# Two routed expert feed-forwards around a chunked gated recurrent attention layer

A Trainium2 kernel in raw Bass, and a series of changes to it. Each change is traced through the code, then its result is given.

The kernel holds 16 tiles of 128 tokens in `X` and runs `ffn(0)`, a recurrent layer over 4 blocks of 4 chunks, and `ffn(1)`. In each feed-forward, tokens are normalised, routed, scattered into expert slots in DRAM by Pool's indirect DMAs, multiplied by their expert's weights block by block, and gathered back. In the recurrent layer the PE projects, attends and transposes through shared PSUM banks, ACT evaluates the exponentials and tanh gates, the DVE keeps the state and the gating, and Pool computes the head norms. Every engine runs its own fixed instruction list, and counting semaphores order them: a bank such as `TR` is passed on by `tr_full` and `tr_free`, whose expected counts `tr_at` derives from a list of uses. `CREDIT` memsets give the reuse semaphores their first increment.

## The inputs

The reference program's inputs, by name, type and shape:

~~~text
L0_attn_x: float32 [4, 512, 128]
L0_attn_ln_g: float32 [128]
L0_attn_ln_b: float32 [128]
L0_attn_mh_g: float32 [8, 64]
L0_attn_mh_b: float32 [8, 64]
L0_attn_W_up_l: float32 [256, 128]
L0_attn_b_up_l: float32 [256]
L0_attn_W_up_r: float32 [512, 128]
L0_attn_b_up_r: float32 [512]
L0_attn_W_down: float32 [128, 512]
L0_attn_b_down: float32 [128]
L0_attn_conv_w: float32 [4]
L0_attn_conv_b: float32 []
L0_attn_W_skip: float32 [512, 256]
L0_attn_b_skip: float32 [512]
L0_attn_W_i: float32 [8, 256]
L0_attn_b_i: float32 [8]
L0_attn_W_f: float32 [8, 256]
L0_attn_b_f: float32 [8]
L0_attn_W_o: float32 [512, 256]
L0_attn_b_o: float32 [512]
L0_attn_W_q: float32 [512, 256]
L0_attn_b_q: float32 [512]
L0_attn_W_k: float32 [512, 256]
L0_attn_b_k: float32 [512]
L0_attn_W_v: float32 [512, 256]
L0_attn_b_v: float32 [512]
L0_ffn_w_router: float32 [128, 8]
L0_ffn_w1: float32 [8, 128, 512]
L0_ffn_b1: float32 [8, 512]
L0_ffn_w2: float32 [8, 512, 128]
L0_ffn_b2: float32 [8, 128]
~~~

## The kernel

This version passes the check below. Parts that the changes do not touch are left out, as marked.

~~~python
from contextlib import ExitStack
import concourse.bass as bass
from concourse import mybir
F32 = mybir.dt.float32
BF16 = mybir.dt.bfloat16
I32 = mybir.dt.int32
U32 = mybir.dt.uint32
ALU = mybir.AluOpType
ACT = mybir.ActivationFunctionType
AX_X = mybir.AxisListType.X
P = 128
D = 128
NT = 16
NB = 4
NC = 4
S = NC * P
NE = 8
F = 512
FC = F // P
NBLK = NT + NE - 1
W1C = F + FC
SLOT = D + 1
RING = 4
H = 8
HD = 64
HID = H * HD
NP_ = H // 2
CAP = 15.0
NEG = -1.0e30
CONST = {}
# ... lines 31 to 35 left out
NCONST = _at
COL = {"g": 0, "b": 1, "bshift": 2, "bul": 10, "bq": 12, "bk": 16, "bif": 20}
NCOL = 21
ROW = {"bv": 0, "bo": 512, "br": 1024, "bsk": 1536, "mhb": 2048, "mhg": 2560, "bdown": 3072, "cw": 3200, "cb": 3204}
NROW = 3205
# ... lines 41 to 43 left out
    def did(self, ins):
        ins.then_inc(self.sem, 1)
        self.n += 1
    def do(self, ins):
        self.did(ins)
        self.eng.wait_ge(self.sem, self.base + self.n)
    def settle(self):
        self.eng.wait_ge(self.sem, self.base + self.n)
    def loop(self, i, per):
        self.before = self.base + self.n
        self.base, self.n, self.per = self.before + i * per, 0, per
    def looped(self, count):
        assert self.n == self.per, (self.n, self.per)
        self.base, self.n = self.before + count * self.per, 0
def macaron(nc, x, consts, colpack, rowpack, w_router, w1, w2, b2, wul, wult, wurt, wqt, wkt, wskt, wvt, wot,
# ... lines 59 to 61 left out
    slots = [nc.dram_tensor(f"slots_{f}", [NBLK * P, SLOT], F32, kind="Internal").ap() for f in range(2)]
    by_token = [nc.dram_tensor(f"by_token_{f}", [NT * P + NBLK * P, D], F32, kind="Internal").ap() for f in range(2)]
    with ExitStack() as ctx:
        def sb(name, shape, dt=F32):
            return ctx.enter_context(nc.sbuf_tensor(name, shape, dt))
        def sem(name):
            return ctx.enter_context(nc.semaphore(name))
        bank = [ctx.enter_context(nc.psum_tensor(f"bank{i}", [P, 512], F32)) for i in range(8)]
        X = sb("X", [P, NT, D])
        K = sb("K", [P, NCONST])
        COLS = sb("COLS", [P, NCOL])
        ROWS = sb("ROWS", [P, NROW])
# ... lines 74 to 76 left out
        WR = sb("WR", [P, NE])
        WUL = sb("WUL", [P, 2, D])
        WULT = sb("WULT", [P, 3 + 256])
        WCT = sb("WCT", [P, 256])
        WURT = sb("WURT", [P, HID])
        WQT = sb("WQT", [P, 2, HID])
        WKT = sb("WKT", [P, 2, HID])
        WSKT = sb("WSKT", [P, 2, HID])
        WVT = sb("WVT", [P, 2, HID])
        WOT = sb("WOT", [P, 2, HID])
        WVF = sb("WVF", [P, HID])
        WOF = sb("WOF", [P, HID])
        WIFT = sb("WIFT", [P, 2, 40])
        WDT = sb("WDT", [P, FC, D])
        HBX = sb("HBX", [P, 2])
        BSH = sb("BSH", [P, 2, 4])
        IDB = sb("IDB", [P, P], BF16)
        MASKB = sb("MASKB", [P, 512], BF16)
        BULB = sb("BULB", [P, 2, P])
        BIAS3 = sb("BIAS3", [65, 4 * HID], BF16)
        BMID = sb("BMID", [1, 4 * HID], BF16)
        ONES3 = sb("ONES3", [65, P], BF16)
        SEL3 = sb("SEL3", [72, H * P], BF16)
        def const(name):
            a, w = CONST[name]
            return K[:, a:a + w]
        def row(name, w):
            return ROWS[:, ROW[name]:ROW[name] + w]
# ... lines 105 to 107 left out
        XN = sb("XN", [P, NT, SLOT])
        XNT = sb("XNT", [P, 4, 512])
        ST = sb("ST", [P, NT, 6])
        LNA = sb("LNA", [P, 8, NT])
        LG = sb("LG", [P, NT, NE])
        EX = sb("EX", [P, NT, NE])
        OH = sb("OH", [P, NT, NE])
        RT = sb("RT", [P, 8, NT])
        TOTE = sb("TOTE", [P, NE, NT])
        INCL = sb("INCL", [P, NE, NT])
        RK = sb("RK", [P, NT, NE])
        CMP = sb("CMP", [P, NE, NT])
        EB = sb("EB", [P, 8, NE])
        BE = sb("BE", [P, 24, NE])
        EIDF = sb("EIDF", [P, 24])
        EID = sb("EID", [P, 24], I32)
        POS = sb("POS", [P, NT], U32)
        MHALF = sb("MHALF", [P, NT])
        XB = sb("XB", [P, RING, SLOT])
        IDX = sb("IDX", [P, RING], U32)
        XBT = sb("XBT", [P, 2, P])
        W1R = sb("W1R", [P, 2, W1C])
        HT = sb("HT", [P, 2, FC, P])
        YB = sb("YB", [P, RING, D])
        QKT = sb("QKT", [P, 8, 512])
        QT, KT = QKT[:, 0:4, :], QKT[:, 4:8, :]
        FILL = QKT[:, :, :].rearrange("p a n -> p (a n)")[:, 0:NBLK * SLOT].rearrange("p (k w) -> p k w", w=SLOT)
        YG = QT.rearrange("p a (t d) -> p (a t) d", d=D)
        ZB = sb("ZB", [P, 4, D])
        UB = sb("UB", [P, 4, D])
        SA = sb("SA", [P, 4, 6])
        LA = sb("LA", [P, 12, 4])
        XT = sb("XT", [P, 512])
        YH = XNT[:, 0:2, :]
        TH = XNT[:, 2:4, :]
        XC = sb("XC", [P, 2, 512])
        TIF = sb("TIF", [40, 512])
        F15 = sb("F15", [H, 512])
        FS = sb("FS", [H, 512])
        GT = sb("GT", [96, 512])
        MM = sb("MM", [H, 512])
        MMID = sb("MMID", [H, 512], BF16)
        M3 = sb("M3", [72, 512], BF16)
        MIN = sb("MIN", [H, NC + 1])
        G3 = sb("G3", [H, NC])
        G3M = sb("G3M", [H, NC, NP_])
        AC = sb("AC", [P, NC, H])
        E12 = sb("E12", [P, NC, 2, H])
        DEC = sb("DEC", [P, NC, NP_])
        KW = sb("KW", [P, H, HD])
        VX = sb("VX", [P, H, HD + 1])
        RTH = sb("RTH", [P, HID])
        xn_flat = XN[:, :, :].rearrange("p t w -> p (t w)")
        OT = xn_flat[:, 0:2 * HID].rearrange("p (i n) -> p i n", i=2)
        GR = xn_flat[:, 2 * HID:4 * HID].rearrange("p (i n) -> p i n", i=2)
        SK = HT[:, :, :, :].rearrange("p i c t -> p i (c t)")
        DT = WVT[:, :, :].rearrange("p i (m t) -> p i m t", t=P)
        PT = WOT[:, :, :].rearrange("p i (m t) -> p i m t", t=P)
        w1r_flat = W1R[:, :, :].rearrange("p i n -> p (i n)")
        H2 = w1r_flat[:, 0:HID].rearrange("p (h d) -> p h d", h=H)
        SQ = w1r_flat[:, HID:2 * HID].rearrange("p (h d) -> p h d", h=H)
        CS = sb("CS", [P, NP_, HD + 1])
        HN = sb("HN", [P, H, HD + 1])
        DN = sb("DN", [P, 2, H])
        HS = sb("HS", [P, 4, H])
        OUT = sb("OUT", [P, HID])
        OUTT = sb("OUTT", [P, FC, P])
        CREDIT = sb("CREDIT", [1, 9])
        x_loaded, consts_loaded, cols_loaded = sem("x_loaded"), sem("consts_loaded"), sem("cols_loaded")
        ffn_loaded, attn_loaded = sem("ffn_loaded"), sem("attn_loaded")
        fill_made, slots_filled, out_stored = sem("fill_made"), sem("slots_filled"), sem("out_stored")
        dve_step, pool_step = sem("dve_step"), sem("pool_step")
        def per_ffn(name):
            return [sem(f"{name}_{f}") for f in range(2)]
        def per_ffn_ring(name, n=RING):
            return [[sem(f"{name}_{f}_{i}") for i in range(n)] for f in range(2)]
# ... lines 184 to 191 left out
        y_full, y_ready, y_sent = per_ffn("y_full"), per_ffn("y_ready"), per_ffn_ring("y_sent")
        y_loaded, ffn_done = per_ffn_ring("y_loaded"), per_ffn("ffn_done")
        folds_ready, fold_full, fold_copied = sem("folds_ready"), sem("fold_full"), sem("fold_copied")
        attn_consts, bias_hi, bias_rest, bias_mid = (sem("attn_consts"), sem("bias_hi"), sem("bias_rest"),
                                                     sem("bias_mid"))
        a_var, a_rstd, z_ready, u_ready = sem("a_var"), sem("a_rstd"), sem("z_ready"), sem("u_ready")
        a_var2, a_rstd2, ubd_ready = sem("a_var2"), sem("a_rstd2"), sem("ubd_ready")
        pj_full, pj_free = sem("pj_full"), [sem(f"pj_free_{i}") for i in range(2)]
# ... lines 200 to 206 left out
        PJ = bank[0:2]
        TR, DM = bank[2], bank[3]
        SB = bank[4:6]
        NB_ = bank[6:8]
        NPJ = 12 + 4 * NC
        TR_USES = ["g", "k0", "o-1", "d-1", "u0", "k1", "u1", "k2", "o0", "d0", "u2", "k3", "o1", "d1", "o2", "d2"]
        NTR = len(TR_USES)
        def pj_use(c, what):
            return 12 + 4 * c + "vors".index(what)
        def pj_read_at(b, u):
            return pj_free[u % 2], b * (NPJ // 2) + u // 2 + 2
        def tr_at(b, use):
            last = use in ("o3", "d3")
            n = TR_USES.index(use[0] + "-1" if last else use) + 1
            if isinstance(b, int) and (use in ("g", "k0") and b == 0 or last and b == NB - 1):
                return b * NTR + n if b == 0 else (b + 1) * NTR + n - 4
            return (b + last) * NTR + n - 2
        def tr_read_at(b, use):
            return tr_free, tr_at(b, use) + 1
        def tr_full_at(b, use):
            return tr_full, tr_at(b, use)
        block = ctx.enter_context(nc.Block())
# ... lines 229 to 236 left out
        TAIL = NBLK // RING * RING
        @block.sync
        def _(sp):
            for q in range(4):
                sp.dma_start(X[:, 4 * q:4 * q + 4, :], x_v[:, 4 * q:4 * q + 4, :]).then_inc(x_loaded, 16)
            sp.dma_start(K[:, :], consts).then_inc(consts_loaded, 16)
            sp.dma_start(WR[:, :], w_router).then_inc(consts_loaded, 16)
            sp.dma_start(COLS[:, :], colpack).then_inc(cols_loaded, 16)
            sp.dma_start(ROWS[:, :], rowpack.partition_broadcast(P)).then_inc(cols_loaded, 16)
            sp.wait_ge(fill_made, 1)
            for f in range(2):
                sp.dma_start(slots[f].rearrange("(k p) w -> p k w", p=P), FILL).then_inc(slots_filled, 16)
            sp.dma_start(W1[:, :, :], w1).then_inc(ffn_loaded, 16)
            sp.dma_start(W2[:, :, :, :], w2).then_inc(ffn_loaded, 16)
            sp.dma_start(B2[:, :, :], b2.partition_broadcast(P)).then_inc(ffn_loaded, 16)
            for f in range(2):
                def load_block(k, j):
                    sp.dma_start(XB[:, j, :], slots[f][bass.ds(k * P, P), :]).then_inc(xb_loaded[f][j], 16)
                def turn(k, j, n, first):
                    if isinstance(k, int) and k + RING >= NBLK:
                        return
                    sp.wait_ge(xbt_full[f], k + 1)
                    sp.wait_ge(idx_copied[f], k + 1)
                    load_block(k + RING, j)
                sp.wait_ge(scattered[f], 16 * NT)
                for j in range(RING):
                    load_block(j, j)
# ... lines 264 to 268 left out
                for j in range(RING):
                    sp.wait_ge(y_sent[f][j], 16 * len(range(j, NBLK, RING)))
                for q in range(4):
                    sp.dma_start(YG[:, 4 * q:4 * q + 4, :], by_token[f][512 * q:512 * (q + 1), :]
                                 .rearrange("(t p) d -> p t d", p=P)).then_inc(y_loaded[f][q], 16)
            for g in range(4):
                sp.wait_ge(ffn_done[1], 4 * g + 4)
                sp.dma_start(out_v[:, 4 * g:4 * g + 4, :], X[:, 4 * g:4 * g + 4, :]).then_inc(out_stored, 16)
            sp.wait_ge(out_stored, 64)
        @block.gpsimd
        def _(pool):
            g = nc.gpsimd
            step = Steps(pool, pool_step)
            step.did(g.memset(MHALF[:, :], -0.5))
            step.did(g.memset(FILL, 0.0))
            pool.wait_ge(consts_loaded, 32)
            step.settle()
            g.tensor_copy(FILL[:, :, D], const("fill")).then_inc(fill_made, 1)
            def ffn(f):
                pool.wait_ge(var_ready[f], 1)
                g.tensor_tensor(LNA[:, 5, :], LNA[:, 4, :], MHALF[:, :], ALU.pow).then_inc(rstd_ready[f], 1)
                step.do(g.tensor_copy(XN[:, :, D], const("token")))
                pool.wait_ge(slots_filled, 32)
                pool.wait_ge(pos_ready[f], 1)
                for t in range(NT):
                    g.indirect_dma_start(out=slots[f], out_offset=bass.IndirectOffsetOnAxis(ap=POS[:, t:t + 1], axis=0),
                                         in_=XN[:, t, :], in_offset=None).then_inc(scattered[f], 16)
                if f == 0:
                    rows = ROWS[0:1, 0:4 * HID]
                    pool.wait_ge(bias_hi, 1)
                    g.tensor_tensor(rows, rows, BIAS3[0:1, :], ALU.subtract).then_inc(bias_rest, 1)
                    pool.wait_ge(bias_mid, 1)
                    g.tensor_tensor(rows, rows, BMID[:, :], ALU.subtract).then_inc(bias_rest, 1)
                for k in range(NBLK):
                    j = k % RING
                    pool.wait_ge(y_ready[f], k + 1)
                    g.indirect_dma_start(out=by_token[f],
                                         out_offset=bass.IndirectOffsetOnAxis(ap=IDX[:, j:j + 1], axis=0),
                                         in_=YB[:, j, :], in_offset=None).then_inc(y_sent[f][j], 16)
            def norms(b):
                pool.wait_ge(a_var, b + 1)
                g.tensor_tensor(LA[:, 5, :], LA[:, 4, :], MHALF[:, 0:4], ALU.pow).then_inc(a_rstd, 1)
                pool.wait_ge(a_var2, b + 1)
                g.tensor_tensor(LA[:, 8, :], LA[:, 7, :], MHALF[:, 0:4], ALU.pow).then_inc(a_rstd2, 1)
                pool.wait_ge(z_ready, b + 1)
                g.tensor_tensor(UB[:, :, :], UB[:, :, :],
                                row("bdown", D).unsqueeze(1).to_broadcast([P, 4, D]), ALU.add).then_inc(ubd_ready, 1)
            def head_norm(b, c):
                n = b * NC + c
                pool.wait_ge(hvar_ready, n + 1)
                step.do(g.tensor_tensor(HS[:, 3, :], HS[:, 2, :], MHALF[:, 0:H], ALU.pow))
                step.do(g.tensor_tensor(H2[:, :, :], H2[:, :, :],
                                        HS[:, 3, :].unsqueeze(2).to_broadcast([P, H, HD]), ALU.mult))
                step.do(g.tensor_tensor(H2[:, :, :], H2[:, :, :],
                                        row("mhg", HID).rearrange("p (h d) -> p h d", h=H), ALU.mult))
                pool.wait_ge(*pj_read_at(b, pj_use(c, "s")))
                g.tensor_tensor(H2[:, :, :].rearrange("p h d -> p (h d)"), H2[:, :, :].rearrange("p h d -> p (h d)"),
                                SK[:, c % 2, :], ALU.add).then_inc(hn_ready, 1)
            def sequence(b, last):
                head_norm(b, 0)
                if not last:
                    norms(b + 1)
                for c in range(1, NC):
                    head_norm(b, c)
            ffn(0)
            pool.wait_ge(cols_loaded, 32)
            norms(0)
            with pool.Fori(0, NB - 1) as b:
# ... lines 337 to 342 left out
        def _(act):
# ... lines 344 to 348 left out
            def ffn(f):
                for q in range(4):
                    act.wait_ge(xt_full[f], q + 1)
                    a.activation(XNT[:, q, :], bank[q % 2][:, :], ACT.Copy).then_inc(xt_copied[f], 1)
                act.wait_ge(shifted[f], 1)
                a.activation(EX[:, :, :], EX[:, :, :], ACT.Exp).then_inc(exp_ready[f], 1)
                if f == 0:
                    for i, dst in enumerate((WVF, WOF)):
                        act.wait_ge(fold_full, 2 * i + 1)
                        a.activation(dst[:, :], bank[4 + 2 * i][:, :], ACT.Copy).then_inc(fold_copied, 1)
                    rows = ROWS[0:1, 0:4 * HID]
                    act.wait_ge(attn_consts, 1)
                    a.activation(BIAS3[0:1, :], rows, ACT.Copy).then_inc(bias_hi, 1)
                    act.wait_ge(bias_rest, 1)
                    a.activation(BMID[:, :], rows, ACT.Copy).then_inc(bias_mid, 1)
                    act.wait_ge(bias_mid, 1)
                    a.activation(BIAS3[32:33, :], BMID[:, :], ACT.Copy)
                    act.wait_ge(bias_rest, 2)
                    a.activation(BIAS3[64:65, :], rows, ACT.Copy).then_inc(bias_hi, 1)
                def x_block(k, j):
                    act.wait_ge(xbt_full[f], k + 1)
                    a.activation(XBT[:, j % 2, :], bank[j % 2][:, 0:P], ACT.Copy).then_inc(xbt_copied[f], 1)
                def relu(k, j):
                    act.wait_ge(h_full[f], 2 * k + 1)
                    for c in range(2):
                        ins = a.activation(HT[:, j % 2, c, :], bank[2 + j % 2][:, c * P:(c + 1) * P], ACT.Relu,
                                           bias=W1R[:, j % 2, F + c:F + c + 1])
                    ins.then_inc(relu_act[f], 1)
                def turn(k, j, n, first):
                    if not (isinstance(k, int) and k + 2 >= NBLK):
                        x_block(k + 2, (j + 2) % RING)
                    if not (isinstance(k, int) and k + 1 >= NBLK):
                        relu(k + 1, (j + 1) % RING)
                x_block(0, 0)
                x_block(1, 1)
                relu(0, 0)
                over_blocks(act, turn)
            def head_in(b):
                act.wait_ge(pj_full, b * NPJ + 1)
                a.activation(XT[:, :], PJ[0][:, :], ACT.Identity, scale=col("g"), bias=col("b")).then_inc(pj_free[0], 1)
            def head_silu(b):
                act.wait_ge(xc_ready, b + 1)
                for j in range(2):
                    act.wait_ge(pj_full, b * NPJ + 2 + j)
                    a.activation(YH[:, j, :], PJ[(1 + j) % 2][:, :], ACT.Identity, scale=0.5,
                                 bias=HBX[:, j:j + 1]).then_inc(pj_free[(1 + j) % 2], 1)
                act.wait_ge(*pj_read_at(b, 1))
                act.wait_ge(*pj_read_at(b, 2))
                a.activation(TH, YH, ACT.Tanh).then_inc(tanh_ready, 1)
            def head_gates(b):
                act.wait_ge(pj_full, b * NPJ + 4)
                a.activation(TIF[0:H, :], PJ[1][0:H, :], ACT.Tanh, scale=1.0 / CAP, bias=col("bif", 0, 0, H))
                a.activation(TIF[32:32 + H, :], PJ[1][32:32 + H, :], ACT.Tanh, scale=1.0 / CAP,
                             bias=col("bif", 0, 32, 32 + H)).then_inc(pj_free[1], 1)
            def head_qk(b):
                for m in range(8):
                    act.wait_ge(pj_full, b * NPJ + 5 + m)
                    a.activation(QKT[:, m, :], PJ[m % 2][:, :], ACT.Identity, bias=col("bq", m))\
                     .then_inc(pj_free[m % 2], 1)
                act.wait_ge(*tr_full_at(b, "g"))
                cols = TR[:, 0:NC * 96].rearrange("p (c q r) -> p c q r", c=NC, q=3)
                a.activation(AC[:, :, :], cols[:, :, 0, 0:H], ACT.Copy)
                a.activation(E12[:, :, :, :], cols[:, :, 1:3, 0:H], ACT.Exp)
                a.activation(DEC[:, :, :], TR[:, 384:384 + NC * NP_].rearrange("p (c m) -> p c m", c=NC), ACT.Exp)\
                    .then_inc(tr_free, 1)
                act.wait_ge(*tr_read_at(b, "g"))
            def take(b, c):
                act.wait_ge(pj_full, b * NPJ + pj_use(c, "v") + 1)
                a.activation(VX[:, :, 0:HD], PJ[0][:, :].rearrange("p (h d) -> p h d", h=H), ACT.Copy)\
                    .then_inc(pj_free[0], 1)
                act.wait_ge(pj_full, b * NPJ + pj_use(c, "o") + 1)
                a.activation(OT[:, c % 2, :], PJ[1][:, :], ACT.Tanh, scale=0.5).then_inc(pj_free[1], 1)
                act.wait_ge(pj_full, b * NPJ + pj_use(c, "r") + 1)
                a.activation(RTH[:, :], PJ[0][:, :], ACT.Tanh, scale=0.5).then_inc(rth_ready, 1)
                act.wait_ge(pj_full, b * NPJ + pj_use(c, "s") + 1)
                if not (isinstance(b, int) and b * NC + c == 0):
                    act.wait_ge(hn_ready, b * NC + c)
                a.activation(SK[:, c % 2, :], PJ[1][:, :], ACT.Copy).then_inc(pj_free[1], 1)
            def decays(b, c):
                n = b * NC + c
                act.wait_ge(pt_ready, 2 * n + 1)
                for hf in range(2):
                    act.wait_ge(dm_full, 2 * n + hf + 1)
                    for m in range(4):
                        h = 2 * m + hf
                        ins = a.activation(DT[:, hf, m, :], DM[:, m * P:(m + 1) * P], ACT.Exp, bias=AC[:, c, h:h + 1])
                    ins.then_inc(decay_ready, 1)
            def squares(b, c):
                act.wait_ge(cen_ready, b * NC + c + 1)
                a.activation(SQ[:, :, :], H2[:, :, :], ACT.Square).then_inc(sq_ready, 1)
            def out_t(b, c):
                act.wait_ge(*tr_full_at(b, f"o{c}"))
                a.activation(OUTT[:, :, :].rearrange("p m t -> p (m t)"), TR[:, :], ACT.Copy).then_inc(tr_free, 1)
            def sequence(b, last):
                decays(b, 0)
                take(b, 1)
                decays(b, 1)
                squares(b, 0)
                take(b, 2)
                out_t(b, 0)
                decays(b, 2)
                squares(b, 1)
                take(b, 3)
                if not last:
                    head_in(b + 1)
                out_t(b, 1)
                if not last:
                    head_silu(b + 1)
                decays(b, 3)
                squares(b, 2)
                out_t(b, 2)
                if not last:
                    head_gates(b + 1)
                squares(b, 3)
                if not last:
                    head_qk(b + 1)
                    take(b + 1, 0)
                out_t(b, 3)
            ffn(0)
            head_in(0)
            head_silu(0)
# ... lines 470 to 477 left out
        def _(pe):
            t_ = nc.tensor
            def mm(o, l, r, start=True, stop=True):
                return t_.matmul(o, l, r, start=start, stop=stop, skip_group_check=True)
            def ffn(f):
                pe.wait_ge(consts_loaded, 32)
                for q in range(4):
                    pe.wait_ge(xn_ready[f], 4 * q + 4)
                    if q >= 2:
                        pe.wait_ge(xt_copied[f], q - 1)
                    for j in range(4):
                        ins = t_.transpose(bank[q % 2][:, j * P:(j + 1) * P], XN[:, 4 * q + j, 0:D], ident)
                    ins.then_inc(xt_full[f], 1)
                for q in range(4):
                    pe.wait_ge(xt_copied[f], q + 1)
                    for j in range(4):
                        t = 4 * q + j
                        ins = mm(bank[2][:, t * NE:(t + 1) * NE], XNT[:, q, j * P:(j + 1) * P], WR[:, :])
                ins.then_inc(logits_full[f], 1)
                pe.wait_ge(onehot_ready[f], 1)
                oh = OH[:, :, :].rearrange("p t e -> p (t e)")
                mm(bank[3][:, 0:P], const("tri"), oh)
                mm(bank[3][:, P:2 * P], const("ones"), oh).then_inc(ranks_full[f], 1)
                if f == 0:
                    pe.wait_ge(attn_loaded, 160)
# ... lines 503 to 510 left out
                    pe.wait_ge(fold_copied, 2)
                    pe.wait_ge(attn_consts, 1)
                pe.wait_ge(ffn_loaded, 48)
                pe.wait_ge(eid_ready[f], 1)
                def turn_x(k, j, n):
                    pe.wait_ge(xb_loaded[f][j], 16 * (n + 1))
                    if not (isinstance(k, int) and k < 2):
                        pe.wait_ge(xbt_copied[f], k - 1)
                    t_.transpose(bank[j % 2][:, 0:P], XB[:, j, 0:D], ident).then_inc(xbt_full[f], 1)
                def up(k, j):
                    pe.wait_ge(xbt_copied[f], k + 1)
# ... lines 522 to 549 left out
            def pj_wait(b, u):
                pe.wait_ge(pj_free[u % 2], b * (NPJ // 2) + u // 2 + 1)
                return PJ[u % 2]
            def tr_wait(b, use):
                pe.wait_ge(tr_free, tr_at(b, use))
                return TR
            def head_z(b):
                pe.wait_ge(z_ready, b + 1)
                dst = pj_wait(b, 0)
                for j in range(4):
                    ins = t_.transpose(dst[:, j * P:(j + 1) * P], ZB[:, j, :], ident)
                ins.then_inc(pj_full, 1)
            def head_x(b):
                pe.wait_ge(*pj_read_at(b, 0))
                for j in range(2):
                    mm(pj_wait(b, 1 + j)[:, :], WCT[:, j * P:(j + 1) * P], XT[:, :]).then_inc(pj_full, 1)
            def head_rest(b):
                pe.wait_ge(xc_ready, b + 2)
                dst = pj_wait(b, 3)
                for j in range(2):
                    ins = mm(dst[0:40, :], WIFT[:, j, :], XC[:, j, :], j == 0, j == 1)
                ins.then_inc(pj_full, 1)
                for w, u0 in ((WQT, 4), (WKT, 8)):
                    for m in range(4):
                        dst = pj_wait(b, u0 + m)
                        for j in range(2):
                            ins = mm(dst[:, :], w[:, j, m * P:(m + 1) * P], XC[:, j, :], j == 0, j == 1)
                        ins.then_inc(pj_full, 1)
                pe.wait_ge(rows_ready, b + 1)
                dst = tr_wait(b, "g")
                for c in range(NC):
                    t_.transpose(dst[:, c * 96:(c + 1) * 96], GT[:, c * P:(c + 1) * P], ident[0:96, 0:96])
                mm(dst[:, 384:384 + NC * NP_], const("decl")[0:H, :], G3M[:, :, :].rearrange("p c m -> p (c m)"))\
                    .then_inc(tr_full, 1)
            def project(b, c):
                at = slice(c * P, (c + 1) * P)
                if c == 0:
                    pe.wait_ge(*pj_read_at(b, 10))
                    pe.wait_ge(*pj_read_at(b, 11))
                dst = tr_wait(b, f"k{c}")
                for m in range(4):
                    ins = t_.transpose(dst[:, m * P:(m + 1) * P], KT[:, m, at], ident)
                ins.then_inc(tr_full, 1)
                for i, (what, parts) in enumerate((("v", [(XT[:, at], WVF[:, :])]), ("o", [(XT[:, at], WOF[:, :])]),
                                                   ("r", [(XT[:, at], WURT[:, :])]),
                                                   ("s", [(XC[:, j, at], WSKT[:, j, :]) for j in range(2)]))):
                    dst = pj_wait(b, pj_use(c, what))
                    mm(dst[:, :], ONES3[:, :], BIAS3[:, i * HID:(i + 1) * HID], True, False)
                    for x_, w_ in parts:
                        ins = mm(dst[:, :], x_, w_, False, x_ is parts[-1][0])
                    ins.then_inc(pj_full, 1)
            def attend(b, c):
# ... lines 602 to 606 left out
                for hf in range(2):
                    rows = slice(hf * HD, (hf + 1) * HD)
                    pe.wait_ge(decay_ready, 2 * n + hf + 1)
                    mm(DM[:, :], IDB[:, :], MASKB[:, :], True, False)
                    for m in range(4):
                        h = 2 * m + hf
                        ins = mm(DM[:, m * P:(m + 1) * P], SEL3[:, h * P:(h + 1) * P], M3[:, at], False, m == 3)
                    ins.then_inc(dm_full, 1)
                    pe.wait_ge(hv_read, 2 * n + 1)
                    for m in range(4):
                        ins = mm(SB[hf][:, m * P:(m + 1) * P], KT[rows, m, at], QT[rows, m, at])
# ... lines 618 to 634 left out
                for hf in range(2):
                    pe.wait_ge(pt_ready, 2 * n + hf + 2)
                    for m in range(4):
                        ins = mm(SB[hf][:, m * 65:(m + 1) * 65], PT[:, hf, m, :], VX[:, 2 * m + hf, :])
                    ins.then_inc(hv_full, 1)
            def finish(b, c):
                pe.wait_ge(outg_ready, b * NC + c + 2)
                dst = tr_wait(b, f"o{c}")
                for m in range(4):
                    ins = t_.transpose(dst[:, m * P:(m + 1) * P], OUT[:, m * P:(m + 1) * P], ident)
                ins.then_inc(tr_full, 1)
                dst = tr_wait(b, f"d{c}")
                for m in range(4):
                    ins = mm(dst[:, 0:D], OUTT[:, m, :], WDT[:, m, :], m == 0, m == 3)
                ins.then_inc(tr_full, 1)
            def sequence(b, last):
                attend(b, 0)
                project(b, 1)
                attend(b, 1)
                project(b, 2)
                finish(b, 0)
                attend(b, 2)
                project(b, 3)
                if not last:
                    head_z(b + 1)
                finish(b, 1)
                if not last:
                    head_x(b + 1)
                attend(b, 3)
                finish(b, 2)
                if not last:
                    head_rest(b + 1)
                    project(b + 1, 0)
                finish(b, 3)
            ffn(0)
            head_z(0)
            head_x(0)
            head_rest(0)
            pe.wait_ge(bias_hi, 2)
            project(0, 0)
            with pe.Fori(0, NB - 1) as b:
                sequence(b, False)
# ... lines 677 to 679 left out
        def _(dve):
# ... lines 681 to 683 left out
            def bc(ap, shape):
                return ap.unsqueeze(len(ap.shape)).to_broadcast(shape)
            def moments(st, w, n):
                did(v.tensor_tensor(w[:, 0, :], st[:, :, 1], st[:, :, 4], ALU.add))
                did(v.tensor_tensor(w[:, 1, :], st[:, :, 1], st[:, :, 4], ALU.subtract))
                do(v.tensor_tensor(w[:, 2, :], st[:, :, 2], st[:, :, 5], ALU.add))
                did(v.tensor_scalar(w[:, 0, :], w[:, 0, :], 0.5, None, ALU.mult))
                do(v.scalar_tensor_tensor(out=w[:, 1, :], in0=w[:, 1, :], scalar=0.25, in1=w[:, 1, :],
                                          op0=ALU.mult, op1=ALU.mult))
                do(v.scalar_tensor_tensor(out=w[:, 3, :], in0=w[:, 2, :], scalar=1.0 / n, in1=w[:, 1, :],
                                          op0=ALU.mult, op1=ALU.add))
# ... lines 695 to 698 left out
                                           in1=X[:, t, :], op0=ALU.mult, op1=ALU.add).then_inc(ffn_done[f], 1)
                dve.wait_ge(ffn_done[f], 4 * q + 4)
            def ffn(f):
                with dve.Fori(0, NT) as t:
                    step.loop(t, 1)
                    did(v.bn_stats(ST[:, t, :], X[:, t, :]))
                step.looped(NT)
                step.settle()
                moments(ST, LNA, D)
                v.tensor_scalar(LNA[:, 4, :], LNA[:, 3, :], 1e-5, None, ALU.add).then_inc(var_ready[f], 1)
                dve.wait_ge(rstd_ready[f], 1)
                with dve.Fori(0, NT) as t:
                    v.tensor_scalar(XN[:, t, 0:D], X[:, t, :], LNA[:, 0, bass.ds(t, 1)], LNA[:, 5, bass.ds(t, 1)],
                                    ALU.subtract, ALU.mult).then_inc(xn_ready[f], 1)
                dve.wait_ge(logits_full[f], 1)
                dve.wait_ge(consts_loaded, 32)
                do(v.tensor_copy(LG[:, :, :].rearrange("p t e -> p (t e)"), bank[2][:, 0:NT * NE]))
                do(v.tensor_reduce(RT[:, 0, :], LG[:, :, :], AX_X, ALU.max))
# ... lines 717 to 771 left out
                def add_b2(k, j):
                    e = dve.value_load(EID[0:1, bass.ds(k, 1)], min_val=0, max_val=NE - 1)
                    dve.wait_ge(y_full[f], k + 1)
                    v.tensor_tensor(YB[:, j, :], bank[6 + j % 2][:, 0:D], B2[:, e, :], ALU.add).then_inc(y_ready[f], 1)
                def turn(k, j, n, first):
                    def within(i):
# ... lines 778 to 797 left out
            def attn_setup():
                dve.wait_ge(attn_loaded, 160)
                dve.wait_ge(cols_loaded, 32)
                for j in range(2):
                    ins = v.tensor_copy(BULB[:, j, :], col("bul", j).to_broadcast([P, P]))
# ... lines 803 to 826 left out
                for i, name in enumerate(("bv", "bo")):
                    dve.wait_ge(fold_full, 2 * i + 2)
                    did(v.tensor_tensor(row(name, HID), bank[5 + 2 * i][:, :], row(name, HID), ALU.add))
                for i, s in enumerate((*pj_free, tr_free, xc_ready, pt_ready, decay_ready, hv_read,
                                       outg_ready, hn_ready)):
                    v.memset(CREDIT[:, i:i + 1], 0.0).then_inc(s, 1)
                step.settle()
                v.memset(MIN[:, :], 0.0).then_inc(attn_consts, 1)
                dve.wait_ge(attn_consts, 1)
            def norms(b):
                for j in range(4):
# ... lines 838 to 851 left out
            def add_u(b):
                xs = X[:, bass.ds(b * 4, 4), :]
                dve.wait_ge(ubd_ready, b + 1)
                do(v.tensor_tensor(xs, xs, UB[:, :, :], ALU.add))
            def silu(b):
                dve.wait_ge(tanh_ready, b + 1)
                v.scalar_tensor_tensor(out=XC[:, :, :], in0=TH, scalar=1.0, in1=YH,
                                       op0=ALU.add, op1=ALU.mult).then_inc(xc_ready, 1)
            def reset_state():
                did(v.memset(CS[:, :, 0:HD], 0.0))
                v.memset(CS[:, :, HD:HD + 1], 1.0).then_inc(cs_ready, 1)
            def gates(b):
                dve.wait_ge(*pj_read_at(b, 3))
                do(v.tensor_scalar(F15[:, :], TIF[32:32 + H, :], CAP, None, ALU.mult))
                do(v.tensor_tensor_scan(FS[:, :], const("reset")[0:H, :], F15[:, :], 0.0, ALU.mult, ALU.add))
                do(v.scalar_tensor_tensor(out=GT[0:H, :], in0=TIF[0:H, :], scalar=CAP, in1=FS[:, :],
                                          op0=ALU.mult, op1=ALU.subtract))
                for c in range(NC):
                    at = slice(c * P, (c + 1) * P)
                    do(v.tensor_tensor_scan(MM[:, at], GT[0:H, at], GT[0:H, at], MIN[:, c:c + 1], ALU.max, ALU.max))
                    if c < NC - 1:
                        last = slice((c + 1) * P - 1, (c + 1) * P)
                        do(v.tensor_tensor(MIN[:, c + 1:c + 2], FS[:, last], MM[:, last], ALU.add))
                m4 = MM[:, :].rearrange("p (c t) -> p c t", c=NC)
                a4 = GT[0:H, :].rearrange("p (c t) -> p c t", c=NC)
                did(v.tensor_tensor(GT[32:32 + H, :].rearrange("p (c t) -> p c t", c=NC),
                                    bc(MIN[:, 0:NC], [H, NC, P]), m4, ALU.subtract))
                did(v.tensor_tensor(GT[64:64 + H, :].rearrange("p (c t) -> p c t", c=NC), a4,
                                    bc(m4[:, :, P - 1], [H, NC, P]), ALU.subtract))
                do(v.tensor_tensor(G3[:, :], MIN[:, 0:NC], m4[:, :, P - 1], ALU.subtract))
                v.tensor_tensor(G3M[:, :, :], bc(G3[:, :], [H, NC, NP_]),
                                const("decr")[0:H, :].unsqueeze(1).to_broadcast([H, NC, NP_]), ALU.mult)\
                    .then_inc(rows_ready, 1)
                do(v.tensor_copy(M3[0:H, :], MM[:, :]))
                do(v.tensor_tensor(MM[:, :], MM[:, :], M3[0:H, :], ALU.subtract))
                do(v.tensor_copy(MMID[:, :], MM[:, :]))
                did(v.tensor_copy(M3[32:32 + H, :], MMID[:, :]))
                do(v.tensor_tensor(MM[:, :], MM[:, :], MMID[:, :], ALU.subtract))
                v.tensor_copy(M3[64:64 + H, :], MM[:, :]).then_inc(m3_ready, 1)
            def take(b, c):
                if c == 0:
                    dve.wait_ge(*tr_read_at(b, "g"))
                dve.wait_ge(*tr_full_at(b, f"k{c}"))
                v.tensor_tensor(KW[:, :, :], TR[:, :].rearrange("p (h d) -> p h d", h=H),
                                bc(E12[:, c, 1, :], [P, H, HD]), ALU.mult).then_inc(tr_free, 1)
                dve.wait_ge(rth_ready, b * NC + c + 1)
                if not (isinstance(b, int) and b * NC + c == 0):
                    dve.wait_ge(outg_ready, b * NC + c)
                v.scalar_tensor_tensor(out=GR[:, c % 2, :], in0=RTH[:, :], scalar=1.0, in1=PJ[0][:, :],
                                       op0=ALU.add, op1=ALU.mult).then_inc(pj_free[0], 1)
            def weigh(b, c):
                n = b * NC + c
                for hf in range(2):
                    dve.wait_ge(st_full, 2 * n + hf + 1)
                    dve.wait_ge(decay_ready, 2 * n + hf + 2)
                    v.tensor_tensor(PT[:, hf, :, :].rearrange("p m t -> p (m t)"), SB[hf][:, :],
                                    DT[:, hf, :, :].rearrange("p m t -> p (m t)"), ALU.mult).then_inc(pt_ready, 1)
            def collect(b, c):
                n = b * NC + c
                hn = HN[:, :, :].rearrange("p (m two) d -> p two m d", two=2)
                e1 = E12[:, c, 0, :].rearrange("p (m two) -> p two m", two=2)
                for hf in range(2):
# ... lines 914 to 916 left out
                    v.tensor_tensor(hn[:, hf], hn[:, hf], SB[hf][:, 0:260].rearrange("p (m d) -> p m d", m=4),
                                    ALU.add).then_inc(hv_read, 1)
                if c < NC - 1:
                    dve.wait_ge(*tr_full_at(b, f"u{c}"))
# ... lines 921 to 923 left out
                    v.tensor_tensor(CS[:, :, :], CS[:, :, :], TR[:, 0:260].rearrange("p (m d) -> p m d", m=4),
                                    ALU.add).then_inc(tr_free, 1)
                    dve.wait_ge(*tr_read_at(b, f"u{c}"))
            def centre(b, c):
                n = b * NC + c
                dve.wait_ge(hv_read, 2 * n + 3)
                do(v.tensor_scalar(DN[:, 0, :], HN[:, :, HD], 1.0, 2.0, ALU.max, ALU.mult))
                do(v.reciprocal(DN[:, 1, :], DN[:, 0, :]))
# ... lines 932 to 940 left out
            def variance(b, c):
                dve.wait_ge(sq_ready, b * NC + c + 1)
                do(v.tensor_reduce(HS[:, 1, :], SQ[:, :, :], AX_X, ALU.add))
                v.tensor_scalar(HS[:, 2, :], HS[:, 1, :], 1.0 / HD, 1e-6, ALU.mult, ALU.add).then_inc(hvar_ready, 1)
            def gate(b, c):
                dve.wait_ge(hn_ready, b * NC + c + 2)
                dve.wait_ge(*pj_read_at(b, pj_use(c, "r")))
                v.tensor_tensor(OUT[:, :], H2[:, :, :].rearrange("p h d -> p (h d)"), GR[:, c % 2, :], ALU.mult)\
                 .then_inc(outg_ready, 1)
            def update_x(b, c):
                dve.wait_ge(*tr_full_at(b, f"d{c}"))
                t = X[:, bass.ds(b * 4 + c, 1), :].rearrange("p a d -> p (a d)")
                v.tensor_tensor(t, t, TR[:, 0:D], ALU.add).then_inc(tr_free, 1)
            def sequence(b, last):
                weigh(b, 0)
# ... lines 956 to 985 left out
                if not last:
                    gates(b + 1)
                variance(b, 3)
                if not last:
                    take(b + 1, 0)
                gate(b, 3)
                update_x(b, 3)
            dve.wait_ge(x_loaded, 64)
            ffn(0)
            add_u(0)
            reset_state()
# ... lines 997 to 999 left out
            PER = 72
# ... lines 1001 to 1004 left out
            sequence(NB - 1, True)
            dve.wait_ge(*tr_read_at(NB - 1, "d3"))
            ffn(1)
def _shape_constants(np):
# ... lines 1009 to 1016 left out
    put("mask", np.tile(np.where(p <= c, 0.0, NEG), (1, 4)))
# ... lines 1018 to 1021 left out
    put("rev", np.tile(NE - np.arange(NE), (P, 1)))
    put("thr", np.tile(P * np.arange(NT), (P, 1)))
    put("fill", NT * P + P * np.arange(NBLK)[None, :] + p)
    put("token", P * np.arange(NT)[None, :] + p)
    put("blk", np.tile(np.arange(24), (P, 1)))
    put("reset", np.tile(np.arange(S) % P != 0, (P, 1)))
    put("reset16", np.tile(np.arange(NE * NT) % NT != 0, (P, 1)))
    return k
def kernel(**inputs):
# ... lines 1031 to 1062 left out
    for name, v in arrays.items():
        arrays[name] = v = np.ascontiguousarray(v)
        args.append(nc.dram_tensor(name, v.shape, _mybir.dt.from_np(v.dtype), kind="ExternalInput").ap())
    args.append(nc.dram_tensor("out", (NT * P, D), F32, kind="ExternalOutput").ap())
# ... lines 1067 to 1070 left out
~~~

## The check

Each version is built for the chip and then run in the instruction-level simulator with its race detector on. The run must end, and the outputs must be finite and agree with the reference within bounds. A version can fail by a data race (a PSUM bank conflict among them), a semaphore race, a deadlock, NaN or inf, wrong values, a read of memory that it has not written, or a refusal by the build. The simulator fills memory that was never written with NaN and refuses most reads of bytes that still belong to an earlier tile.

## Change 1, to the kernel above

~~~diff
--- before.py
+++ after.py
@@ -895,8 +895,7 @@
                 v.tensor_tensor(KW[:, :, :], TR[:, :].rearrange("p (h d) -> p h d", h=H),
                                 bc(E12[:, c, 1, :], [P, H, HD]), ALU.mult).then_inc(tr_free, 1)
                 dve.wait_ge(rth_ready, b * NC + c + 1)
-                if not (isinstance(b, int) and b * NC + c == 0):
-                    dve.wait_ge(outg_ready, b * NC + c)
+                dve.wait_ge(outg_ready, b * NC + max(c, 1))
                 v.scalar_tensor_tensor(out=GR[:, c % 2, :], in0=RTH[:, :], scalar=1.0, in1=PJ[0][:, :],
                                        op0=ALU.add, op1=ALU.mult).then_inc(pj_free[0], 1)
             def weigh(b, c):
@@ -986,9 +985,9 @@
                 if not last:
                     gates(b + 1)
                 variance(b, 3)
+                gate(b, 3)
                 if not last:
                     take(b + 1, 0)
-                gate(b, 3)
                 update_x(b, 3)
             dve.wait_ge(x_loaded, 64)
             ffn(0)
~~~

The DVE's `take` now always waits on `outg_ready`, at `b * NC + max(c, 1)`, and `gate(b, 3)` moves ahead of `take(b + 1, 0)`. Two things are to be checked: whether each `outg_ready` count awaited in `take` comes from the credit or a `gate` issued earlier, and whether `gate(b, 3)` writes `OUT` only after the PE's `o2` transposes have read it.

The `CREDIT` memset raises `outg_ready` to 1 and every `gate` adds 1, so `gate(b, c)` leaves it at 4b + c + 2. For c of 1, 2 and 3, `max(c, 1)` is c and the counts are unchanged. `take(0, 0)` asks for 1, the credit. `take(b + 1, 0)` asks for 4b + 5, the count that `gate(b, 3)` posts, and that `gate` now stands directly before it. `gate(b, 3)` itself needs `head_norm(b, 3)`, which needs `variance(b, 3)` and the `SK` copy of `take(b, 3)`, both issued earlier.

`finish(b, 2)` reads `OUT` in four transposes, and the last one posts `tr_full` for `o2`. Matmuls complete in program order, as the Trainium skill states (TensorE: Matmul & The Clock Gate). ACT awaits that count in `out_t(b, 2)` before it issues `squares(b, 3)`, and `variance(b, 3)` awaits the resulting `sq_ready` of 4b + 4. `gate(b, 3)` follows `variance(b, 3)`, so it rewrites `OUT` after the transposes have read it.

Verdict: it passes the check.

Result: the version passed the check.

## Change 2, to the kernel above

~~~diff
--- before.py
+++ after.py
@@ -216,11 +216,10 @@
         def pj_read_at(b, u):
             return pj_free[u % 2], b * (NPJ // 2) + u // 2 + 2
         def tr_at(b, use):
-            last = use in ("o3", "d3")
-            n = TR_USES.index(use[0] + "-1" if last else use) + 1
-            if isinstance(b, int) and (use in ("g", "k0") and b == 0 or last and b == NB - 1):
-                return b * NTR + n if b == 0 else (b + 1) * NTR + n - 4
-            return (b + last) * NTR + n - 2
+            if use in ("o3", "d3"):
+                b, use = b + 1, use[0] + "-1"
+            n = TR_USES.index(use) + 1
+            return n if isinstance(b, int) and b == 0 and use in ("g", "k0") else b * NTR + n - 2
         def tr_read_at(b, use):
             return tr_free, tr_at(b, use) + 1
         def tr_full_at(b, use):
~~~

The change rewrites `tr_at` so that `o3` and `d3` become `o-1` and `d-1` of the next block, with one special case for `g` and `k0` of block 0. Two things are to be checked: whether `tr_at` for `o3` and `d3` at `b == NB - 1` equals their actual place among the uses of `TR`, and whether `g` and `k0` keep their places at `b == 0`.

`TR` has 64 uses in all: 4 `g`, 12 `u`, and 16 each of `k`, `o` and `d`. The `o3` and `d3` of block 3 come last, so their places are 63 and 64. For them the new `tr_at` sets b to 4 and looks up `o-1` and `d-1`, whose n is 3 and 4. It returns 4 * 16 + 3 - 2 = 65 and 66. Block 4 never runs, yet its `g` and `k0` have been counted.

At b == 0, `g` and `k0` return n, which is 1 and 2, their true places.

In `finish(3, 3)` the PE waits in `tr_wait` for `tr_free` of 65. The credit and the 62 earlier reads give 63. The only reads still to come are those of `out_t(3, 3)` and `update_x(3, 3)`. ACT's `out_t(3, 3)` awaits `tr_full` of 65, which stands at 62 until the PE issues the transposes it is holding back, and `update_x(3, 3)` awaits 66. The PE waits for ACT and the DVE, both wait for the PE, and the DVE never starts `ffn(1)`.

Verdict: it deadlocks.

Result: the version deadlocked.

~~~text
DeadlockException: Deadlock detected!
simulate(): machine quiescent with 44 timeline(s) still parked — deadlock:
  core 0 I-1191: parked on SemWait { wait: SyncWait { sync_type: semaphore, id: 197, ant_name: Some("tr_full"), wait_mode: sem_ge_imm, wait_value: Some(65), wait_reg: None }, receive_overhead_ns: 8 }
  core 0 I-1193: parked on DeviceAcquire { device: Engine { engine: Activation, component: WAIT_STAGE }, role: OTHER, parts: DeviceParts { mask: 65535, mode: 0 } }
  core 0 I-1195: parked on DeviceAcquire { device: Engine { engine: Activation, component: WAIT_STAGE }, role: OTHER, parts: DeviceParts { mask: 65535, mode: 0 } }
  core 0 I-1197: parked on DeviceAcquire { device: Engine { engine: Activation, component: WAIT_STAGE }, role: OTHER, parts: DeviceParts { mask: 65535, mode: 0 } }
[cut]
~~~

## Change 3, on top of change 1

~~~diff
--- before.py
+++ after.py
@@ -209,18 +209,17 @@
         SB = bank[4:6]
         NB_ = bank[6:8]
         NPJ = 12 + 4 * NC
-        TR_USES = ["g", "k0", "o-1", "d-1", "u0", "k1", "u1", "k2", "o0", "d0", "u2", "k3", "o1", "d1", "o2", "d2"]
+        TR_USES = ["g", "o-1", "d-1", "k0", "u0", "k1", "u1", "k2", "o0", "d0", "u2", "k3", "o1", "d1", "o2", "d2"]
         NTR = len(TR_USES)
         def pj_use(c, what):
             return 12 + 4 * c + "vors".index(what)
         def pj_read_at(b, u):
             return pj_free[u % 2], b * (NPJ // 2) + u // 2 + 2
         def tr_at(b, use):
-            last = use in ("o3", "d3")
-            n = TR_USES.index(use[0] + "-1" if last else use) + 1
-            if isinstance(b, int) and (use in ("g", "k0") and b == 0 or last and b == NB - 1):
-                return b * NTR + n if b == 0 else (b + 1) * NTR + n - 4
-            return (b + last) * NTR + n - 2
+            if use in ("o3", "d3"):
+                b, use = b + 1, use[0] + "-1"
+            n = TR_USES.index(use) + 1
+            return 1 if isinstance(b, int) and b == 0 and use == "g" else b * NTR + n - 2
         def tr_read_at(b, use):
             return tr_free, tr_at(b, use) + 1
         def tr_full_at(b, use):
@@ -462,8 +461,9 @@
                 squares(b, 3)
                 if not last:
                     head_qk(b + 1)
+                out_t(b, 3)
+                if not last:
                     take(b + 1, 0)
-                out_t(b, 3)
             ffn(0)
             head_in(0)
             head_silu(0)
@@ -664,8 +664,9 @@
                 finish(b, 2)
                 if not last:
                     head_rest(b + 1)
+                finish(b, 3)
+                if not last:
                     project(b + 1, 0)
-                finish(b, 3)
             ffn(0)
             head_z(0)
             head_x(0)
~~~

The change places `o3` and `d3` ahead of the next block's `k0` in `TR_USES`, in the PE's and ACT's `sequence`, and in a rewritten `tr_at`. Two things are to be checked: whether `tr_at` gives the last block's `o3` and `d3` their actual places in `TR`, and whether the DVE's order of `take(b + 1, 0)` and `update_x(b, 3)` agrees with that of `k0` and `d3`.

In the new list `o-1` is entry 2 and `d-1` entry 3, so `tr_at(3, "o3")` is 4 * 16 + 2 - 2 = 64 and `d3` gets 65. `d2` of block 3 is use 62 and no `g` of block 4 is issued, so the actual places are 63 and 64. That is a fault, but it lies at the end of block 3.

At the end of block 0 the counts are 15 for the next `g`, 16 for `o3`, 17 for `d3` and 18 for the next `k0`. The PE issues `finish(0, 3)` before `project(1, 0)`, while the DVE still issues `take(1, 0)` before `update_x(0, 3)`.

Reading `g` brings `tr_free` to 16, so `o3` goes; `out_t(0, 3)` makes it 17, so `d3` goes and `tr_full` is 17. For `k0` the PE needs `tr_free` of 18, which only `update_x(0, 3)` can post. The DVE has not reached it: it sits in `take(1, 0)` awaiting `tr_full` of 18, which only `k0` posts. The circle closes in the loop's first trip, so block 3 is never met.

Verdict: it deadlocks.

Result: the version deadlocked.

~~~text
DeadlockException: Deadlock detected!
simulate(): machine quiescent with 28 timeline(s) still parked — deadlock:
  core 0 I-1085: parked on SemWait { wait: SyncWait { sync_type: semaphore, id: 194, ant_name: Some("pj_full"), wait_mode: sem_ge_reg, wait_value: None, wait_reg: Some("Activation_tmp_1082") }, receive_overhead_ns: 8 }
  core 0 I-1087: parked on DeviceAcquire { device: Engine { engine: Activation, component: WAIT_STAGE }, role: OTHER, parts: DeviceParts { mask: 65535, mode: 0 } }
  core 0 I-148: parked on SemWait { wait: SyncWait { sync_type: semaphore, id: 133, ant_name: Some("scattered_1"), wait_mode: sem_ge_imm, wait_value: Some(256), wait_reg: None }, receive_overhead_ns: 0 }
  core 0 I-2487: parked on DeviceAcquire { device: Engine { engine: PE, component: WAIT_STAGE }, role: OTHER, parts: DeviceParts { mask: 65535, mode: 0 } }
[cut]
~~~

## Change 4, to the kernel above

~~~diff
--- before.py
+++ after.py
@@ -827,6 +827,14 @@
                 for i, name in enumerate(("bv", "bo")):
                     dve.wait_ge(fold_full, 2 * i + 2)
                     did(v.tensor_tensor(row(name, HID), bank[5 + 2 * i][:, :], row(name, HID), ALU.add))
+                rows = ROWS[0:1, 0:4 * HID]
+                step.settle()
+                do(v.tensor_copy(BIAS3[0:1, :], rows))
+                do(v.tensor_tensor(rows, rows, BIAS3[0:1, :], ALU.subtract))
+                do(v.tensor_copy(BMID[:, :], rows))
+                did(v.tensor_copy(BIAS3[32:33, :], BMID[:, :]))
+                do(v.tensor_tensor(rows, rows, BMID[:, :], ALU.subtract))
+                did(v.tensor_copy(BIAS3[64:65, :], rows))
                 for i, s in enumerate((*pj_free, tr_free, xc_ready, pt_ready, decay_ready, hv_read,
                                        outg_ready, hn_ready)):
                     v.memset(CREDIT[:, i:i + 1], 0.0).then_inc(s, 1)
@@ -990,7 +998,6 @@
                     take(b + 1, 0)
                 gate(b, 3)
                 update_x(b, 3)
-            dve.wait_ge(x_loaded, 64)
             ffn(0)
             add_u(0)
             reset_state()
~~~

The DVE's `attn_setup` gains a three-part split of the bias rows into `BIAS3`, and the wait on `x_loaded` before `ffn(0)` is deleted. Two things are to be checked: whether `bn_stats` in `ffn(0)` reads `X` only after its loads have landed, and whether `BIAS3` holds the three intended parts once the ACT and Pool steps after `attn_consts` have run too.

SP loads `X` with four DMAs, each adding 16 to `x_loaded`, and the deleted line was the DVE's wait for all 64. `ffn(0)` opens with the loop over `NT`, whose first instruction is `did(v.bn_stats(ST[:, t, :], X[:, t, :]))`. `step.loop` only sets counters and `did` only attaches and counts an increment, so neither waits. The Trainium skill (DMA: Bandwidth & Descriptors) gives a DMA about 2 µs of fixed cost and counts data as landed only at the full increment. The first `bn_stats` therefore reads `X` before any load has filled it. A chip would read stale bytes there.

The second place holds another fault. The DVE's split reduces `rows` in place to the bias minus its first two parts. `attn_consts` then releases ACT's unchanged copy of `rows` into `BIAS3[0:1, :]`, and rows 32 and 64 are overwritten in turn, so the parts sum to the remainder instead of the bias. ACT reaches this only after `xt_full`, which depends on the statistics of `X`, so the unwritten read comes first.

Verdict: it reads memory that it has not written, or goes out of bounds.

Result: the version read memory that it had not written, or went out of bounds.

~~~text
RuntimeError: Attempt to read data for sbuf tensor X (id: 6) accessed memory that's uninitialized
~~~

## Change 5, to the kernel above

~~~diff
--- before.py
+++ after.py
@@ -421,8 +421,7 @@
                 act.wait_ge(pj_full, b * NPJ + pj_use(c, "r") + 1)
                 a.activation(RTH[:, :], PJ[0][:, :], ACT.Tanh, scale=0.5).then_inc(rth_ready, 1)
                 act.wait_ge(pj_full, b * NPJ + pj_use(c, "s") + 1)
-                if not (isinstance(b, int) and b * NC + c == 0):
-                    act.wait_ge(hn_ready, b * NC + c)
+                act.wait_ge(hn_ready, b * NC + max(c, 1))
                 a.activation(SK[:, c % 2, :], PJ[1][:, :], ACT.Copy).then_inc(pj_free[1], 1)
             def decays(b, c):
                 n = b * NC + c
~~~

ACT's `take` now always waits on `hn_ready` before it writes `SK`, at `b * NC + max(c, 1)`. Two things are to be checked: whether `head_norm(b, 3)` can finish without anything ACT issues after the wait in `take(b + 1, 0)`, and whether the `CREDIT` increment brings `hn_ready` to 1 for `take(0, 0)`.

`take(b + 1, 0)` now asks for `hn_ready` of 4b + 5, the credit plus 4b + 4 head norms, of which `head_norm(b, 3)` is the last. That one needs `hvar_ready` from `variance(b, 3)`, hence `sq_ready` from ACT's `squares(b, 3)`, and `pj_free[1]` from the `SK` copy in `take(b, 3)`. Both ACT instructions stand ahead of the new wait. `gates(b + 1)`, which the DVE issues before `variance(b, 3)`, needs ACT's `head_gates(b + 1)`, also ahead. What ACT issues after the wait, the next `SK` copy and `out_t(b, 3)`, is not among these needs, so no circle forms.

For `take(0, 0)` the count is 0 + `max(0, 1)` = 1. `CREDIT` has nine columns and `hn_ready` is the ninth semaphore in the tuple, so its memset supplies that 1 without any head norm.

`SK[:, c % 2, :]` was last read by the head norm two chunks back, which leaves `hn_ready` at 4b + c. Every wait asks for at least that, so the slot is free when ACT writes it.

Verdict: it passes the check.

Result: the version passed the check.

## Change 6, to the kernel above

~~~diff
--- before.py
+++ after.py
@@ -481,18 +481,18 @@
                 return t_.matmul(o, l, r, start=start, stop=stop, skip_group_check=True)
             def ffn(f):
                 pe.wait_ge(consts_loaded, 32)
-                for q in range(4):
-                    pe.wait_ge(xn_ready[f], 4 * q + 4)
-                    if q >= 2:
-                        pe.wait_ge(xt_copied[f], q - 1)
-                    for j in range(4):
-                        ins = t_.transpose(bank[q % 2][:, j * P:(j + 1) * P], XN[:, 4 * q + j, 0:D], ident)
-                    ins.then_inc(xt_full[f], 1)
-                for q in range(4):
-                    pe.wait_ge(xt_copied[f], q + 1)
-                    for j in range(4):
-                        t = 4 * q + j
-                        ins = mm(bank[2][:, t * NE:(t + 1) * NE], XNT[:, q, j * P:(j + 1) * P], WR[:, :])
+                for q in range(5):
+                    if q < 4:
+                        pe.wait_ge(xn_ready[f], 4 * q + 4)
+                        if q >= 2:
+                            pe.wait_ge(xt_copied[f], q - 1)
+                        for j in range(4):
+                            ins = t_.transpose(bank[q % 2][:, j * P:(j + 1) * P], XN[:, 4 * q + j, 0:D], ident)
+                        ins.then_inc(xt_full[f], 1)
+                    if q >= 1:
+                        pe.wait_ge(xt_copied[f], q)
+                        for t in range(4 * q - 4, 4 * q):
+                            ins = mm(bank[2][:, t * NE:(t + 1) * NE], XNT[:, q - 1, t % 4 * P:(t % 4 + 1) * P], WR[:, :])
                 ins.then_inc(logits_full[f], 1)
                 pe.wait_ge(onehot_ready[f], 1)
                 oh = OH[:, :, :].rearrange("p t e -> p (t e)")
~~~

In the PE's `ffn`, the router matmuls of each group now follow the next group's transposes instead of waiting for all four groups. Two things are to be checked: whether each matmul reads `XNT[:, q - 1]` only after the copy that `xt_copied` counts for it, and whether the transposes refill `bank[q % 2]` only after ACT has read the earlier group from it.

ACT copies bank `q % 2` into `XNT[:, q, :]` and adds 1 to `xt_copied[f]`, four times in order. The matmuls in trip q read `XNT[:, q - 1]`, the output of copy number q, and they follow `pe.wait_ge(xt_copied[f], q)` for q of 1 to 4. That copy needs `xt_full[f]` of q, posted by the transposes of the previous trip, so the wait can always be met. The range `4 * q - 4` to `4 * q - 1` with `t % 4` covers all 16 tiles once, each in its own `NE` columns of `bank[2]`.

Groups 2 and 3 refill banks 0 and 1, whose earlier contents were groups 0 and 1. Before them the PE waits for `xt_copied[f]` of 1 and 2, the counts that ACT's copies of those groups post on completion.

Each router matmul starts and stops its own sum, so nothing accumulates across the interleaving. `ins` ends as the matmul of tile 15, and matmuls complete in program order, so `logits_full[f]` covers all 16.

Verdict: it passes the check.

Result: the version passed the check.

## Change 7, on top of change 6

~~~diff
--- before.py
+++ after.py
@@ -173,7 +173,8 @@
         OUT = sb("OUT", [P, HID])
         OUTT = sb("OUTT", [P, FC, P])
         CREDIT = sb("CREDIT", [1, 9])
-        x_loaded, consts_loaded, cols_loaded = sem("x_loaded"), sem("consts_loaded"), sem("cols_loaded")
+        x_loaded = [sem(f"x_loaded_{q}") for q in range(4)]
+        consts_loaded, cols_loaded = sem("consts_loaded"), sem("cols_loaded")
         ffn_loaded, attn_loaded = sem("ffn_loaded"), sem("attn_loaded")
         fill_made, slots_filled, out_stored = sem("fill_made"), sem("slots_filled"), sem("out_stored")
         dve_step, pool_step = sem("dve_step"), sem("pool_step")
@@ -192,8 +193,7 @@
         y_full, y_ready, y_sent = per_ffn("y_full"), per_ffn("y_ready"), per_ffn_ring("y_sent")
         y_loaded, ffn_done = per_ffn_ring("y_loaded"), per_ffn("ffn_done")
         folds_ready, fold_full, fold_copied = sem("folds_ready"), sem("fold_full"), sem("fold_copied")
-        attn_consts, bias_hi, bias_rest, bias_mid = (sem("attn_consts"), sem("bias_hi"), sem("bias_rest"),
-                                                     sem("bias_mid"))
+        attn_consts = sem("attn_consts")
         a_var, a_rstd, z_ready, u_ready = sem("a_var"), sem("a_rstd"), sem("z_ready"), sem("u_ready")
         a_var2, a_rstd2, ubd_ready = sem("a_var2"), sem("a_rstd2"), sem("ubd_ready")
         pj_full, pj_free = sem("pj_full"), [sem(f"pj_free_{i}") for i in range(2)]
@@ -238,7 +238,7 @@
         @block.sync
         def _(sp):
             for q in range(4):
-                sp.dma_start(X[:, 4 * q:4 * q + 4, :], x_v[:, 4 * q:4 * q + 4, :]).then_inc(x_loaded, 16)
+                sp.dma_start(X[:, 4 * q:4 * q + 4, :], x_v[:, 4 * q:4 * q + 4, :]).then_inc(x_loaded[q], 16)
             sp.dma_start(K[:, :], consts).then_inc(consts_loaded, 16)
             sp.dma_start(WR[:, :], w_router).then_inc(consts_loaded, 16)
             sp.dma_start(COLS[:, :], colpack).then_inc(cols_loaded, 16)
@@ -281,24 +281,19 @@
             step = Steps(pool, pool_step)
             step.did(g.memset(MHALF[:, :], -0.5))
             step.did(g.memset(FILL, 0.0))
-            pool.wait_ge(consts_loaded, 32)
             step.settle()
-            g.tensor_copy(FILL[:, :, D], const("fill")).then_inc(fill_made, 1)
             def ffn(f):
                 pool.wait_ge(var_ready[f], 1)
                 g.tensor_tensor(LNA[:, 5, :], LNA[:, 4, :], MHALF[:, :], ALU.pow).then_inc(rstd_ready[f], 1)
+                if f == 0:
+                    pool.wait_ge(consts_loaded, 32)
+                    g.tensor_copy(FILL[:, :, D], const("fill")).then_inc(fill_made, 1)
                 step.do(g.tensor_copy(XN[:, :, D], const("token")))
                 pool.wait_ge(slots_filled, 32)
                 pool.wait_ge(pos_ready[f], 1)
                 for t in range(NT):
                     g.indirect_dma_start(out=slots[f], out_offset=bass.IndirectOffsetOnAxis(ap=POS[:, t:t + 1], axis=0),
                                          in_=XN[:, t, :], in_offset=None).then_inc(scattered[f], 16)
-                if f == 0:
-                    rows = ROWS[0:1, 0:4 * HID]
-                    pool.wait_ge(bias_hi, 1)
-                    g.tensor_tensor(rows, rows, BIAS3[0:1, :], ALU.subtract).then_inc(bias_rest, 1)
-                    pool.wait_ge(bias_mid, 1)
-                    g.tensor_tensor(rows, rows, BMID[:, :], ALU.subtract).then_inc(bias_rest, 1)
                 for k in range(NBLK):
                     j = k % RING
                     pool.wait_ge(y_ready[f], k + 1)
@@ -356,15 +351,6 @@
                     for i, dst in enumerate((WVF, WOF)):
                         act.wait_ge(fold_full, 2 * i + 1)
                         a.activation(dst[:, :], bank[4 + 2 * i][:, :], ACT.Copy).then_inc(fold_copied, 1)
-                    rows = ROWS[0:1, 0:4 * HID]
-                    act.wait_ge(attn_consts, 1)
-                    a.activation(BIAS3[0:1, :], rows, ACT.Copy).then_inc(bias_hi, 1)
-                    act.wait_ge(bias_rest, 1)
-                    a.activation(BMID[:, :], rows, ACT.Copy).then_inc(bias_mid, 1)
-                    act.wait_ge(bias_mid, 1)
-                    a.activation(BIAS3[32:33, :], BMID[:, :], ACT.Copy)
-                    act.wait_ge(bias_rest, 2)
-                    a.activation(BIAS3[64:65, :], rows, ACT.Copy).then_inc(bias_hi, 1)
                 def x_block(k, j):
                     act.wait_ge(xbt_full[f], k + 1)
                     a.activation(XBT[:, j % 2, :], bank[j % 2][:, 0:P], ACT.Copy).then_inc(xbt_copied[f], 1)
@@ -670,7 +656,6 @@
             head_z(0)
             head_x(0)
             head_rest(0)
-            pe.wait_ge(bias_hi, 2)
             project(0, 0)
             with pe.Fori(0, NB - 1) as b:
                 sequence(b, False)
@@ -699,10 +684,10 @@
                                            in1=X[:, t, :], op0=ALU.mult, op1=ALU.add).then_inc(ffn_done[f], 1)
                 dve.wait_ge(ffn_done[f], 4 * q + 4)
             def ffn(f):
-                with dve.Fori(0, NT) as t:
-                    step.loop(t, 1)
+                for t in range(NT):
+                    if f == 0 and t % 4 == 0:
+                        dve.wait_ge(x_loaded[t // 4], 16)
                     did(v.bn_stats(ST[:, t, :], X[:, t, :]))
-                step.looped(NT)
                 step.settle()
                 moments(ST, LNA, D)
                 v.tensor_scalar(LNA[:, 4, :], LNA[:, 3, :], 1e-5, None, ALU.add).then_inc(var_ready[f], 1)
@@ -827,6 +812,14 @@
                 for i, name in enumerate(("bv", "bo")):
                     dve.wait_ge(fold_full, 2 * i + 2)
                     did(v.tensor_tensor(row(name, HID), bank[5 + 2 * i][:, :], row(name, HID), ALU.add))
+                rows = ROWS[0:1, 0:4 * HID]
+                step.settle()
+                do(v.tensor_copy(BIAS3[0:1, :], rows))
+                do(v.tensor_tensor(rows, rows, BIAS3[0:1, :], ALU.subtract))
+                do(v.tensor_copy(BMID[:, :], rows))
+                did(v.tensor_copy(BIAS3[32:33, :], BMID[:, :]))
+                do(v.tensor_tensor(rows, rows, BMID[:, :], ALU.subtract))
+                did(v.tensor_copy(BIAS3[64:65, :], rows))
                 for i, s in enumerate((*pj_free, tr_free, xc_ready, pt_ready, decay_ready, hv_read,
                                        outg_ready, hn_ready)):
                     v.memset(CREDIT[:, i:i + 1], 0.0).then_inc(s, 1)
@@ -990,7 +983,6 @@
                     take(b + 1, 0)
                 gate(b, 3)
                 update_x(b, 3)
-            dve.wait_ge(x_loaded, 64)
             ffn(0)
             add_u(0)
             reset_state()
~~~

The change gives each quarter of `X` its own load semaphore, unrolls the `bn_stats` loop, moves Pool's `FILL` copy after the `rstd_ready` step, and moves the bias split from ACT and Pool to the DVE. Two things are to be checked: whether `attn_consts` orders every write of `BIAS3` before `project(0, 0)`, and whether `fill_made` is reached without depending on anything SP issues after waiting on it.

In `attn_setup` the added `step.settle()` awaits the two fold additions into `ROWS`. Each `do` then waits for every step counted so far, so the subtractions see finished copies. The last write, to `BIAS3[64:65, :]`, is a `did`, and the `step.settle()` after the credits awaits it. Only then does the memset of `MIN` post `attn_consts`. The PE passes `pe.wait_ge(attn_consts, 1)` in `ffn(0)`, ahead of `project(0, 0)`, and ACT's writes of `BIAS3` and Pool's of `rows` are deleted.

SP waits on `fill_made` after issuing the loads of `X`, `K`, `WR`, `COLS` and `ROWS`. Pool's `FILL` copy needs `consts_loaded` of 32, from `K` and `WR`, and `var_ready[0]`, which rests on 16 `bn_stats`. Those wait for `x_loaded[0]` to `x_loaded[3]`, each fed by a single DMA, so 16 there means that this quarter has landed. The memset of `FILL` is settled before Pool's `ffn(0)`. Everything `fill_made` needs from SP is issued before SP's wait.

Verdict: it passes the check.

Result: the version passed the check.
